# Start-up order of the gather tables: column staging, node splitting, the first one-hot gathers and the relative-index chunks

A Trainium2 kernel in raw Bass, reviewed for correctness before it was run.

## The reference

~~~python
import numpy as np
import jax
import jax.numpy as jnp
def _softmax(x, axis=-1):
    return jax.nn.softmax(x, axis=axis)
def _gelu(x):
    return jax.nn.gelu(x, approximate=True)
def _silu(x):
    return jax.nn.silu(x)
def _sigmoid(x):
    return jax.nn.sigmoid(x)
def _layernorm(x, axis=-1, eps=1e-05):
    m = jnp.mean(x, axis=axis, keepdims=True)
    v = jnp.var(x, axis=axis, keepdims=True)
    return (x - m) / jnp.sqrt(v + eps)
def _scatter_add(tgt, idx, src, axis=0):
    return tgt.at[idx].add(src)
def _segment_sum(src, seg, n):
    return jax.ops.segment_sum(src, seg, n)
kernel_name = 'mk_gnn_resnorm_d1_gnn_r8_71a1ea'
def setup_inputs(seed: int=0):
    np.random.seed(seed)
    _w = jnp.asarray
    def _rec_inputs():
        import jax
        import jax.numpy as jnp
        _gk = jax.random.key(seed)
        x = 0.0001712 + 1 * jax.random.normal(jax.random.fold_in(_gk, 1), (12500, 16), jnp.float32)
        src = jax.random.randint(jax.random.fold_in(_gk, 2), (400000,), 0, 12500, jnp.int32)
        dst = jnp.minimum((12500 * jax.random.uniform(jax.random.fold_in(_gk, 3), (400000,)) ** 2.0).astype(jnp.int32), 99999)
        _o = jnp.argsort(dst, stable=True)
        src = src[_o]
        dst = dst[_o]
        edge_attr_13 = 2.91757e-06 + 0.999892 * jax.random.normal(jax.random.fold_in(_gk, 12), (400000, 13), jnp.float32)
        return (x, src, dst, edge_attr_13)
    x, src, dst, edge_attr_13 = _rec_inputs()
    def _L0_gnn_setup():
        import jax, jax.numpy as jnp
        import numpy as np
        N = 6250
        E = 100000
        NC = 16
        FDIM = 13
        HID = 32
        NREPEATS = 2
        def _gru_cell(x, h, w_ih, w_hh, b_ih, b_hh):
            gi = x @ w_ih.T + b_ih
            gh = h @ w_hh.T + b_hh
            i_r, i_z, i_n = jnp.split(gi, 3, axis=1)
            h_r, h_z, h_n = jnp.split(gh, 3, axis=1)
            r = jax.nn.sigmoid(i_r + h_r)
            z = jax.nn.sigmoid(i_z + h_z)
            n = jnp.tanh(i_n + r * h_n)
            return (1.0 - z) * n + z * h
        key = jax.random.key(seed)
        ks = jax.random.split(key, 10)
        hx = jax.random.normal(ks[0], (N, NC), dtype=jnp.float32)
        edgefeats = jax.random.normal(ks[1], (E, FDIM), dtype=jnp.float32)
        edge_src = jax.random.randint(ks[2], (E,), 0, N, dtype=jnp.int32)
        edge_dst = jax.random.randint(ks[3], (E,), 0, N, dtype=jnp.int32)
        fnet_w1 = jax.random.normal(ks[4], (FDIM, HID), dtype=jnp.float32) * (1.0 / np.sqrt(FDIM))
        fnet_b1 = jnp.zeros((HID,), dtype=jnp.float32)
        fnet_w2 = jax.random.normal(ks[5], (HID, NC * NC), dtype=jnp.float32) * (0.1 / np.sqrt(HID))
        fnet_b2 = jnp.zeros((NC * NC,), dtype=jnp.float32)
        gru_w_ih = jax.random.normal(ks[6], (3 * NC, NC), dtype=jnp.float32) * (1.0 / np.sqrt(NC))
        gru_w_hh = jax.random.normal(ks[7], (3 * NC, NC), dtype=jnp.float32) * (1.0 / np.sqrt(NC))
        gru_b_ih = jnp.zeros((3 * NC,), dtype=jnp.float32)
        gru_b_hh = jnp.zeros((3 * NC,), dtype=jnp.float32)
        return {'hx': hx, 'edgefeats': edgefeats, 'edge_src': edge_src, 'edge_dst': edge_dst, 'fnet_w1': fnet_w1, 'fnet_b1': fnet_b1, 'fnet_w2': fnet_w2, 'fnet_b2': fnet_b2, 'gru_w_ih': gru_w_ih, 'gru_w_hh': gru_w_hh, 'gru_b_ih': gru_b_ih, 'gru_b_hh': gru_b_hh}
    _L0_gnn_all = _L0_gnn_setup()
    _L0_gnn_in = {k: v for k, v in _L0_gnn_all.items() if k in ('fnet_w1', 'fnet_b1', 'fnet_w2', 'fnet_b2', 'gru_w_ih', 'gru_w_hh', 'gru_b_ih', 'gru_b_hh')}
    del _L0_gnn_all
    return {'x': x, 'src': src, 'dst': dst, 'edge_attr_13': edge_attr_13, 'L0_gnn_fnet_w1': _L0_gnn_in['fnet_w1'], 'L0_gnn_fnet_b1': _L0_gnn_in['fnet_b1'], 'L0_gnn_fnet_w2': _L0_gnn_in['fnet_w2'], 'L0_gnn_fnet_b2': _L0_gnn_in['fnet_b2'], 'L0_gnn_gru_w_ih': _L0_gnn_in['gru_w_ih'], 'L0_gnn_gru_w_hh': _L0_gnn_in['gru_w_hh'], 'L0_gnn_gru_b_ih': _L0_gnn_in['gru_b_ih'], 'L0_gnn_gru_b_hh': _L0_gnn_in['gru_b_hh']}
def reference(x, src, dst, edge_attr_13, L0_gnn_fnet_w1, L0_gnn_fnet_b1, L0_gnn_fnet_w2, L0_gnn_fnet_b2, L0_gnn_gru_w_ih, L0_gnn_gru_w_hh, L0_gnn_gru_b_ih, L0_gnn_gru_b_hh):
    import jax
    import jax.numpy as jnp
    def _L0_gnn_ref(hx, edgefeats, edge_src, edge_dst, fnet_w1, fnet_b1, fnet_w2, fnet_b2, gru_w_ih, gru_w_hh, gru_b_ih, gru_b_hh):
        import jax, jax.numpy as jnp
        import numpy as np
        N = 6250
        E = 100000
        NC = 16
        FDIM = 13
        HID = 32
        NREPEATS = 2
        def _gru_cell(x, h, w_ih, w_hh, b_ih, b_hh):
            gi = x @ w_ih.T + b_ih
            gh = h @ w_hh.T + b_hh
            i_r, i_z, i_n = jnp.split(gi, 3, axis=1)
            h_r, h_z, h_n = jnp.split(gh, 3, axis=1)
            r = jax.nn.sigmoid(i_r + h_r)
            z = jax.nn.sigmoid(i_z + h_z)
            n = jnp.tanh(i_n + r * h_n)
            return (1.0 - z) * n + z * h
        n_nodes, nc = hx.shape
        w = jax.nn.relu(edgefeats @ fnet_w1 + fnet_b1) @ fnet_w2 + fnet_b2
        W = w.reshape(-1, nc, nc)
        deg = jax.ops.segment_sum(jnp.ones((edge_dst.shape[0],), hx.dtype), edge_dst, num_segments=n_nodes)
        inv_deg = 1.0 / jnp.maximum(deg, 1.0)
        for _ in range(NREPEATS):
            xj = hx[edge_src]
            m = jnp.einsum('ei,eio->eo', xj, W)
            agg = jax.ops.segment_sum(m, edge_dst, num_segments=n_nodes)
            agg = agg * inv_deg[:, None]
            hx = _gru_cell(agg, hx, gru_w_ih, gru_w_hh, gru_b_ih, gru_b_hh)
        return hx
    x = _layernorm(x + _L0_gnn_ref(x, edge_attr_13, src, dst, L0_gnn_fnet_w1, L0_gnn_fnet_b1, L0_gnn_fnet_w2, L0_gnn_fnet_b2, L0_gnn_gru_w_ih, L0_gnn_gru_w_hh, L0_gnn_gru_b_ih, L0_gnn_gru_b_hh), axis=-1)
    return x
_drawn_inputs = setup_inputs
def setup_inputs(seed=0):
    import zlib
    import numpy as np
    out = dict(_drawn_inputs(seed))
    spreads = {'L0_gnn_fnet_b1': (0.0, 2.0),
     'L0_gnn_fnet_b2': (0.0, 0.1),
     'L0_gnn_gru_b_ih': (0.0, 0.1),
     'L0_gnn_gru_b_hh': (0.0, 0.1)}
    factors = {'edge_attr_13': 3.022, 'L0_gnn_fnet_w1': 3.017}
    for name, (base, spread) in spreads.items():
        noise = np.random.default_rng([zlib.crc32(name.encode()), seed]).standard_normal(out[name].shape)
        drawn = base * np.exp(spread * noise) if base else spread * noise
        out[name] = jnp.asarray(drawn.astype(out[name].dtype))
    for name, factor in factors.items():
        out[name] = (out[name] * factor).astype(out[name].dtype)
    return out
~~~

## The kernel before

This version passed the check below.

Parts that the change does not touch are left out, as marked.

~~~python
from contextlib import ExitStack
import concourse.bass as bass
from concourse import mybir
P = 128
BANK = 512
F32 = mybir.dt.float32
I32 = mybir.dt.int32
U32 = mybir.dt.uint32
ALU = mybir.AluOpType
ACT = mybir.ActivationFunctionType
AX_X = mybir.AxisListType.X
WIN = 10
SPAN = 144
XWIN = 64
TPB = 16
BPS = 4
TPS = TPB * BPS
HT = BPS * 2
HPS = TPS // HT
TSETS = 2
TQ = TPB // TSETS
STEPS_OF = HPS // TSETS
BPR = 2
GROUPS = 8
CNT = 32
SPLIT = 3
AHEAD = 2 * BPS
CHUNK = 12
LN_EPS = 1e-5
BY_PE = ((3, 3, 3, 3, 3, 3, 3, 3), (3, 3, 3, 4, 3, 3, 3, 4))
LEAD = 4
DUO = 2
DUOS = TQ // DUO
ROW32 = 32
LOOP_PAIRS = 7
GT = [max(r[k] for r in BY_PE) for k in range(HPS)]
TG = sum(GT)
SOURCES = [max(GT[k] for k in range(m, HPS, 2)) for m in range(2)]
SLOTS = max(GT)
PICKED = 2560
PARTS = 2
LOW_BITS = 12
AR = 28
KB = 4
WHOLE = 3
TAIL = 64
CUT = 320
SIDE = 64
# ... lines 49 to 53 left out
def gnn_program(nc, x, x_t, src_tiles, src_pe_rows, src_pe_cols, dst_rows, dst_tiles, ef_t, w1_diag, w2_io, w2_oi,
                gates, gate_b, mix_w, out):
    N, C = x.shape
    NSUP = dst_rows.shape[0]
    SE = TPS * P
    EFR = ef_t.shape[1]
    HA = w2_oi.shape[0]
    HID = HA - 1
    WC = C * C
    CA = C + 1
    EDGE_TILES = 3125
    NBLK = NSUP * BPS
    NR = NBLK // BPR
    TPR = TPB * BPR
    NT = NSUP * TPS
    PAIRS = NSUP // 2
    FILL_ROWS = ROW32 - DUO * WIN
    HEAD = P * WHOLE * AR
    TAIL_FULL = (N - HEAD) // AR
    ROUNDS = 2
    NS, RP, JN = 4, 98, 4
    GW = RP * JN
    GN = NS * GW
    HALF = GW // 2
    DEG_ROWS = GROUPS * NS * 2
    RJ = NS * JN
    LAST_P = (N - (GROUPS - 1) * GN - (NS - 1) * GW) // JN
    ZW = 218
# ... lines 82 to 87 left out
    def is_real(s, at):
        return not isinstance(s, int) or s * TPS + (at % BPS) * TPB + at // BPS < EDGE_TILES
    def ring(rnd, i, par):
        whole = rnd * NSUP + par
        return whole % 2, i + (whole // 2 + 1)
    def pool_places(rnd, s, k):
        made = 0 if isinstance(s, int) and s == 0 else BY_PE[rnd][k]
        return [at for at in range(k * HT, (k + 1) * HT - made) if is_real(s, at)]
    def landed(rnd, i, par, k):
# ... lines 97 to 100 left out
        first = len(pool_places(rnd, 0, k)) - usual if par == 0 else 0
        last = len(pool_places(rnd, NSUP - 1, k)) - usual if isinstance(i, int) and i == PAIRS else 0
        return i * (16 * usual) + 16 * (earlier + usual + first + last)
    def keys_use(rnd, i, par):
# ... lines 105 to 113 left out
    table2 = nc.dram_tensor("h_rows", [GROUPS * GN, C], F32, kind="Internal").ap()
    meta_d = nc.dram_tensor("meta_d", [2, NBLK], I32, kind="Internal").ap()
    base_d = nc.dram_tensor("base_d", [NR, TPR], F32, kind="Internal").ap()
    low_d = nc.dram_tensor("low_d", [NR, BPR], F32, kind="Internal").ap()
    key_d = nc.dram_tensor("key_d", [NSUP, TG * P], I16, kind="Internal").ap()
    h_d = nc.dram_tensor("h_d", [NSUP, P, TPS * HA], F32, kind="Internal").ap()
    shift_d = nc.dram_tensor("shift_d", [TQ, NR, 2 * BPR], F32, kind="Internal").ap()
    with ExitStack() as ctx:
        def sb(name, shape, dt=F32):
            return ctx.enter_context(nc.sbuf_tensor(name, shape, dt))
        def ps(name, shape):
            return ctx.enter_context(nc.psum_tensor(name, shape, F32))
        def sem(name):
            return ctx.enter_context(nc.semaphore(name))
# ... lines 128 to 147 left out
        perm = sb("perm", [NR, TQ, 2 * BPR])
        meta_w = sb("meta_w", [NR, 2, BPR], I32)
        meta = sb("meta", [1, 2 * NBLK + NSUP], I32)
        idx = sb("idx", [P, 2, TPS], I32)
        ef = sb("ef", [EFR, 2, HPS, P])
        h_sb = sb("h_sb", [P, 2, TPS, HA])
# ... lines 154 to 158 left out
        pev = shared[:, 0:C * TPB * WIN].rearrange("p (i t n) -> p i t n", i=C, n=WIN)
        near_tmp, far_tmp = (shared[:, lo:lo + CHUNK * TPB] for lo in (PICKED + 3 * C * AR, PICKED + 3 * C * AR + CHUNK * TPB))
        picked = shared[:, PICKED:PICKED + SLOTS * C * AR].rearrange("p (m c a) -> p m c a", m=SLOTS, a=AR)
        agg_sb = sb("agg_sb", [P, TSETS, DUOS, ROW32])
# ... lines 163 to 177 left out
        keys = sb("keys", [P, 2, TG * P], I16)
        at_pe = sb("at_pe", [P, NSUP * TG], I16)
        parts = sb("parts", [P, WHOLE * PARTS + 1, AR * C], F32R)
        src_hot = [sb(f"src_hot{m}", [P, KB, SOURCES[m] * P], F32R) for m in range(2)]
        neg_key = sb("neg_key", [P, KB])
        at_hot = sb("at_hot", [P, TG, AR])
        stat_all = sb("stat_all", [P, 2, GROUPS, RJ])
        dst_nat = acc_all[:, 0:TPR * P].bitcast(I32)
        rest = acc_all[0:NR, (2 * TPR + 32) * P:(2 * TPR + 32) * P + 5 * TPR]
        lo_hi = rest[:, 0:2 * TPR].rearrange("s (k t) -> s k t", k=2)
        over, far = (rest[:, m * TPR:(m + 1) * TPR] for m in (2, 3))
        far_i = rest[:, 4 * TPR:5 * TPR].bitcast(I32)
        stat = stat_all[0:RP]
        low_b = stat_all[:].rearrange("p k q j -> p (k q j)")[:, 0:NBLK]
        base_b = mh[:]
        dst_sb = rel[:].bitcast(I32)
        counts = ef[:].rearrange("r a k e -> r (a k e)")
        deg_two = counts[0:DEG_ROWS, 0:2 * HALF].rearrange("k (m w) -> k m w", m=2)
# ... lines 196 to 208 left out
        tail_part = parts[:, PARTS * WHOLE]
        key_row, src_col, key_col = (
            acc_all[0:p, (TPR + m) * P:(TPR + m) * P + w] for p, m, w in
            ((2 * NSUP, 20, TG * P // 2), (P, 36, NSUP * TG), (P, 48, NSUP * TG)))
        whole_row = fan[:].rearrange("p k a b c -> p (k a b c)")[0:2 * NSUP, 0:TG * P // 2]
        whole_col = acc_all[:, (TPR + 20) * P:(TPR + 20) * P + NSUP * TG]
        key_out = src_row.bitcast(I16)[:, 0:TG * P // 2]
        rz_q = spare[:, 0:4 * GW].rearrange("p (k m w) -> p k m w", k=2, m=2)
# ... lines 217 to 238 left out
        I_R, I_Z, I_N, H_R, H_Z, H_N = range(6)
# ... lines 240 to 272 left out
        s_src = sem("s_src")
        s_src_col = sem("s_src_col")
        s_staged = sem("s_staged")
        s_key = sem("s_key")
        s_key_d = sem("s_key_d")
        s_keys = [sem(f"s_keys{k}") for k in range(2)]
        s_node = sem("s_node")
        s_parts = sem("s_parts")
        s_at_hot = sem("s_at_hot")
        s_src_far = sem("s_src_far")
# ... lines 283 to 339 left out
        NET_LOADS = 2 + BPS
        LANES = ((0, WIN), (WIN, WIN), (2 * WIN, WIN), (3 * WIN, ROW32 - 3 * WIN))
        LANE_LOADS = len(LANES) * DUOS - 1
        GRU_LOADS = 3
        SIDES = 3 * NS
        SIDE_FROM, SIDE_EACH = 2, 2
        FILLED_NET = 1
        FILLED_TAIL = 2
        NODE_LOADS = (5, 3)
# ... lines 349 to 371 left out
        def for_supers(eng, emit, many=1):
# ... lines 373 to 381 left out
            emit(PAIRS, 0)
        def is_first(i, par):
            return isinstance(i, int) and i == 0 and par == 0
        def is_last(i):
            return isinstance(i, int) and i == PAIRS
        def wait_pos(eng, s, value):
            if not (isinstance(value, int) and value <= 0):
                eng.wait_ge(s, value)
        @block.sync
        def _(sp):
# ... lines 392 to 410 left out
            for rnd in range(ROUNDS):
                def emit(i, par, rnd=rnd):
                    sup = 2 * i + par
                    done = rnd * NSUP + sup - 1
                    buf, _ = ring(rnd, i, par)
                    wait_pos(sp, s_super, done)
                    sp.dma_start(idx[:, buf, :], src_tiles[bass.ds(sup * P, P), :]).then_inc(s_idx[buf], 16)
                    if is_last(i) and rnd == 0:
                        sp.dma_start(h_of, x_t).then_inc(s_mh, 16)
                    if is_first(i, par) and rnd == 0:
                        sp.dma_start(src_row.bitcast(I32), src_pe_rows).then_inc(s_src, 16)
                        sp.wait_ge(s_dst_nat, 16)
                    if rnd == 0:
                        if is_first(i, par):
                            sp.dma_start(ef[:, buf], ef_t[bass.ds(sup, 1)].rearrange("a r k e -> r (a k) e")).then_inc(
                                s_ef[buf], 16)
                        if not is_last(i):
                            wait_pos(sp, s_h, sup * HPS)
                            sp.dma_start(ef[:, 1 - buf], ef_t[bass.ds(sup + 1, 1)].rearrange("a r k e -> r (a k) e")).then_inc(
                                s_ef[1 - buf], 16)
                    if is_first(i, par) and rnd == 0:
                        sp.dma_start(head_f[0],
                                     x[0:HEAD, :].rearrange("(p n) c -> p (n c)", p=P)).then_inc(s_node, 16)
                        sp.wait_ge(s_fill, FILLED_TAIL)
                        for lo in (0, TAIL):
                            sp.dma_start(tail_f[0][lo:lo + TAIL_FULL, :],
                                         x[HEAD:HEAD + TAIL_FULL * AR, :].rearrange("(p n) c -> p (n c)", n=AR)).then_inc(
                                             s_node, 16)
                            sp.dma_start(tail_f[0][lo + TAIL_FULL:lo + TAIL_FULL + 1, 0:(N - HEAD - TAIL_FULL * AR) * C],
                                         x[HEAD + TAIL_FULL * AR:N, :].rearrange("(p n) c -> p (n c)", p=1)).then_inc(
                                             s_node, 16)
                        sp.dma_start(src_col.bitcast(I32), src_pe_cols).then_inc(s_src_col, 16)
                        sp.wait_ge(s_key, 1)
                        sp.dma_start(key_d.rearrange("s (h w) -> (s h) w", h=2), key_out).then_inc(s_key_d, 16)
                        sp.wait_ge(s_key_d, 16)
                    if not is_last(i):
                        wait_pos(sp, s_src_hot, pe_total(rnd) if is_first(i, par) else pe_count(rnd, sup, 0))
                        if is_first(i, par) and rnd > 0:
                            sp.wait_ge(s_rz_sum, NS * rnd)
                        sp.dma_start(keys[:, 1 - buf, :],
                                     key_d[bass.ds(sup + 1, 1), :].to_broadcast([P, TG * P])).then_inc(
                                         s_keys[1 - buf], 16)
                    if rnd == 0 and isinstance(i, int) and i == 0 and par == 1:
                        loads_of_later()
                    if rnd == 0 and not is_first(i, par):
                        sp.wait_ge(s_relu, sup * HPS)
                        sp.dma_start(h_d[bass.ds(sup - 1, 1)].rearrange("a p w -> p (a w)"),
                                     h_sb[:, 1 - buf].rearrange("p t k -> p (t k)")).then_inc(s_h_out[1 - buf], 16)
                    if rnd == 0 and isinstance(i, int) and i == 0 and par == 1:
                        sp.wait_ge(s_staged, 1)
                        for lo, many in ((0, SIDE), (SIDE, CNT + 1)):
                            sp.dma_start(acc_all[lo:lo + many, :].rearrange("a (n w) -> a n w", w=ZW),
                                         agg_t[0:many, 1].rearrange("a b c -> a (b c)")[:, 0:ZW].unsqueeze(1)
                                         .to_broadcast([many, (N + SPAN) // ZW, ZW])).then_inc(s_acc, 16)
                    if rnd > 0:
                        if is_first(i, par):
                            sp.wait_ge(s_h_out[0], 16 * (PAIRS + 1))
                            sp.wait_ge(s_h_out[1], 16 * PAIRS)
                        sp.wait_ge(s_p, done * HPS)
                        if isinstance(i, int) and i == 0 and par == 1:
                            sp.wait_ge(s_parts, rnd + 1)
                        sp.dma_start(h_sb[:, buf].rearrange("p t k -> p (t k)"),
                                     h_d[bass.ds(sup, 1)].rearrange("a p w -> p (a w)")).then_inc(s_h_in[buf], 16)
                    if is_first(i, par) and rnd > 0:
                        sp.wait_ge(s_g, pe_total(rnd))
                        sp.wait_ge(s_table, 16 * NS * rnd)
                        sp.dma_start(head_f[1],
                                     table2[0:HEAD, :].rearrange("(p n) c -> p (n c)", p=P)).then_inc(s_node, 16)
                        for lo in (0, TAIL):
                            sp.dma_start(tail_f[1][lo:lo + TAIL, :],
                                         table2[HEAD:HEAD + TAIL * AR, :].rearrange("(p n) c -> p (n c)", n=AR)).then_inc(
# ... lines 482 to 504 left out
        def _(pool):
# ... lines 506 to 521 left out
            for rnd in range(ROUNDS):
# ... lines 523 to 525 left out
                def emit(i, par, rnd=rnd, rows_of=rows_of):
# ... lines 527 to 530 left out
                    for k in range(HPS):
                        if not (rnd == 0 and isinstance(i, int) and i == 0):
                            wait_pos(pool, s_p, (rnd * NSUP + sup) * HPS + (k - LEAD + 1))
                            pool.nop(nofuse=True)
# ... lines 535 to 553 left out
        def _(act):
# ... lines 555 to 580 left out
            def src_hots(rnd, i, par, s, k):
# ... lines 582 to 587 left out
                else:
                    wait_pos(act, s_g, pe_count(rnd, s, 0) - (1 - k) * (0 if isinstance(s, int) and s == 1 else BY_PE[rnd][HPS - 1]))
                for kb in range(KB):
                    act.activation(src_hot[k % 2][:, kb, 0:some * P], keys[:, buf, first * P:(first + some) * P],
# ... lines 592 to 627 left out
            for rnd in range(ROUNDS):
                def emit(i, par, rnd=rnd):
                    sup = rnd * NSUP + 2 * i + par
                    buf, _ = ring(rnd, i, par)
                    for k in range(HPS):
                        if k == 0 and not is_last(i):
                            src_hots(rnd, i + par, 1 - par, 2 * i + par + 1, 0)
                        if k == 0 and not is_first(i, par):
                            keep_agg(sup - 1)
                        if k > 0 and k + 1 < HPS and not is_last(i):
                            src_hots(rnd, i + par, 1 - par, 2 * i + par + 1, k + 1)
                        keep_products(sup, k)
                        if is_last(i) and k >= SIDE_FROM:
                            keep_sides(rnd, k)
                        if rnd == 0 and not is_last(i):
                            if k == 0:
                                wait_pos(act, s_h_out[1 - buf], 16 * (i + par))
                            relu(sup + 1, 1 - buf, k)
                        if k == 2 and not is_first(i, par):
                            keep_turned(sup - 1, 1 - buf)
                        if not is_last(i) and k == 0:
                            src_hots(rnd, i + par, 1 - par, 2 * i + par + 1, 1)
                for_supers(act, emit)
# ... lines 651 to 680 left out
        def _(pe):
            pe.wait_ge(s_net, 16 * NET_LOADS)
            def hidden(rnd, i, par, sup, k):
# ... lines 684 to 687 left out
                pe.matmul(ps_h[:, 0:HT * HA], ef[:, buf, k, :], w1_sb[:],
                          start=True, stop=True).then_inc(s_h, 1)
            def gather_rows(rnd, s, k):
                for j, (n, _, _) in enumerate(pe_tiles(rnd, k)):
                    pe.wait_ge(s_src_hot, pe_count(rnd, s, n) + 1)
                    if isinstance(s, int) and s == 1 and slot_free(rnd, k, j) < 0:
                        wait_pos(pe, s_picked, pe_total(rnd))
                    else:
# ... lines 696 to 758 left out
                    gate(side_banks[m % 3], (H_R, H_Z, H_N)[g], h_of, c).then_inc(s_side, 1)
            for k in range(HPS):
                hidden(0, 0, 0, 0, k)
            pe.wait_ge(s_ident, 1)
            tiles_x = pe.alloc_register("tiles_x")
            pe.reg_mov(tiles_x, 0)
            sums_x = pe.alloc_register("sums_x")
            pe.reg_mov(sums_x, 0)
            for rnd in range(ROUNDS):
                if rnd > 0:
                    pe.wait_ge(s_rows, NS * rnd)
                def emit(i, par, rnd=rnd):
                    s = 2 * i + par
                    sup = rnd * NSUP + s
                    buf, _ = ring(rnd, i, par)
                    if rnd == 0:
                        pe.wait_ge(s_relu, (sup + 1) * HPS)
                    else:
                        pe.wait_ge(s_h_in[buf], 16 * (i + 1))
                    for k in range(HPS):
                        products(sup, buf, k)
                        if not is_first(i, par):
                            if k == 0:
                                pe.wait_ge(s_super, sup)
                                own_sums(rnd, sup - 1, 1 - buf, 1)
                                aggregate(sup - 1)
                            if k == 2:
                                pe.wait_ge(s_sums, TSETS * sup)
                                turn(sup - 1)
                            if k - 4 in range(visits(rnd)):
                                scatter(rnd, sup - 1, 1 - buf, k - 4)
                        if k == 6:
                            if not is_first(i, par):
                                pe.wait_ge(s_add, sup * BPS)
                            own_sums(rnd, sup, buf, 0)
                        if rnd == 0 and not is_last(i):
                            hidden(rnd, i + par, 1 - par, sup + 1, k)
                        if not is_last(i):
                            if is_first(i, par) and k == 0:
                                pe.wait_ge(s_parts, rnd + 1)
                            gather_rows(rnd, s + 1, k)
                        elif k >= SIDE_FROM:
                            side_gates(rnd, k)
                    if is_first(i, par) and rnd == 0:
                        pe.wait_ge(s_more, 1)
                    more = pe.value_load(meta[0:1, bass.ds(s + 2 * NBLK, 1)],
                                         min_val=0, max_val=N // XWIN + 1)
                    with pe.If(more > 0):
                        with pe.Fori(0, BPS) as b:
                            n_x = pe.value_load(meta[0:1, bass.ds(s * BPS + b + NBLK, 1)],
                                                min_val=0, max_val=N // XWIN + 1)
                            with pe.If(n_x > 0):
                                with pe.Fori(0, TPB):
                                    pe.reg_add(tiles_x, tiles_x, 1)
                                    pe.wait_ge(s_stage_x, tiles_x)
                                    pe.matmul(ps_x[0:HA, 0:P], h_x[:], ident[:],
                                              start=True, stop=True).then_inc(s_turn_x, 1)
                                    pe.wait_ge(s_ht_x, tiles_x)
                                    pe.matmul(ps_x[:, P:P + WC], h_xt[:], w2_sb[:],
                                              start=True, stop=True).then_inc(s_w_x, 1)
                                    with pe.Fori(0, n_x):
# ... lines 820 to 889 left out
        def _(dve):
# ... lines 891 to 905 left out
            dve.memset(hot_sb[:], 0.0)
            def key_of(key, src, whole):
                link(dve.tensor_scalar(whole.bitcast(I32), src.bitcast(I32), 0.5, 1.0 / AR, ALU.add, ALU.mult))
                link(dve.tensor_scalar(key, whole.bitcast(I32), float(AR), None, ALU.mult))
                link(dve.tensor_tensor(whole, src.bitcast(I32), key, ALU.subtract))
                link(dve.tensor_scalar(whole, whole, 0.0, float(AR), ALU.is_lt, ALU.mult))
                link(dve.tensor_tensor(key, key, whole, ALU.subtract))
            dve.wait_ge(s_src, 16)
            key_of(key_row, src_row, whole_row)
            dve.tensor_copy(key_out, key_row).then_inc(s_key, 1)
            dve.wait_ge(s_dst_nat, 16)
            by_tile = dst_nat[0:NR, :].rearrange("s (t e) -> s t e", t=TPR)
# ... lines 918 to 925 left out
            dve.tensor_tensor(by_block(shift[:]), by_block(lo_hi[:, 0, :]), low_t,
                              ALU.subtract).then_inc(s_tab, 1)
            dve.tensor_tensor(by_block(far), by_block(lo_hi[:, 1, :]), low_t,
                              ALU.subtract).then_inc(s_tab, 1)
            dve.tensor_tensor(over, lo_hi[:, 1, :], lo_hi[:, 0, :], ALU.subtract).then_inc(s_tab, 1)
            dve.wait_ge(s_tab, 6)
            dve.tensor_scalar(low_less[:], low[:], -float(XWIN), None, ALU.add)
            link(dve.tensor_scalar(base[:], shift[:], float(XWIN), None, ALU.add))
            link(dve.scalar_tensor_tensor(out=base[:], in0=shift[:], scalar=float(SPAN - WIN) + 0.5, in1=base[:],
                                          op0=ALU.is_ge, op1=ALU.mult))
            link(dve.tensor_tensor(base[:], lo_hi[:, 0, :], base[:], ALU.subtract))
            dve.drain().then_inc(s_base, 1)
            dve.tensor_copy(perm[:].rearrange("s q (b j) -> s b j q", j=TSETS),
# ... lines 939 to 952 left out
            dve.drain().then_inc(s_tab, 1)
            def split_nodes(rnd):
                dve.wait_ge(s_node, 16 * sum(NODE_LOADS[:rnd + 1]))
                def upper_of(whole):
                    upper = upper_f[rnd][:, 0:whole.shape[1]]
                    link(dve.tensor_scalar(upper.bitcast(U32), whole.bitcast(U32), LOW_BITS, LOW_BITS,
                                           ALU.logical_shift_right, ALU.logical_shift_left))
                    return upper
                for lo in range(0, WHOLE * AR * C, CUT):
                    hi = min(lo + CUT, WHOLE * AR * C)
                    whole = head_f[rnd][:, lo:hi]
                    upper = upper_of(whole)
                    dve.tensor_copy(head_part[0][:, lo:hi], upper)
                    link(dve.tensor_tensor(head_part[1][:, lo:hi], whole, upper, ALU.subtract))
                for lo in range(0, AR * C, CUT):
                    hi = min(lo + CUT, AR * C)
                    whole = tail_f[rnd][:, lo:hi]
                    upper = upper_of(whole)
                    dve.tensor_copy(tail_part[0:TAIL, lo:hi], upper[0:TAIL])
                    link(dve.tensor_tensor(tail_part[TAIL:P, lo:hi], whole[TAIL:P], upper[TAIL:P], ALU.subtract))
                dve.drain().then_inc(s_parts, 1)
            split_nodes(0)
            dve.wait_ge(s_dst, 16)
            dve.wait_ge(s_base_b, 32)
            def relative(lo, hi):
                def cut(t):
                    return t[:, lo * TPB:hi * TPB]
                def in_tiles(t):
                    return t.rearrange("p (b t) -> p b t", t=TPB)
                w = (hi - lo) * TPB
                near_of, more = near_tmp[:, 0:w], far_tmp[:, 0:w]
                link(dve.tensor_tensor(near_of, cut(dst_sb), cut(base_b), ALU.subtract))
                link(dve.tensor_tensor(in_tiles(more), in_tiles(cut(base_b)),
                                       low_b[:, lo:hi].unsqueeze(2).to_broadcast([P, hi - lo, TPB]), ALU.subtract))
                link(dve.scalar_tensor_tensor(out=more, in0=near_of, scalar=float(WIN) - 0.5, in1=more,
                                              op0=ALU.is_ge, op1=ALU.mult))
                link(dve.tensor_tensor(cut(rel).rearrange("p (s t b) -> p s b t", t=TPB, b=BPS),
                                       near_of.rearrange("p (s b t) -> p s b t", t=TPB, b=BPS),
                                       more.rearrange("p (s b t) -> p s b t", t=TPB, b=BPS), ALU.add))
            relative(0, AHEAD)
            def columns_of_tiles():
                dve.wait_ge(s_src_col, 16)
                key_of(key_col, src_col, whole_col)
                dve.tensor_tensor(at_pe[:], src_col.bitcast(I32), key_col, ALU.subtract).then_inc(s_staged, 1)
                dve.wait_ge(s_staged, 1)
            def places_of_tiles():
                dve.wait_ge(s_meta, 16)
                dve.tensor_reduce(meta[0:1, 2 * NBLK:2 * NBLK + NSUP],
                                  meta[0:1, NBLK:2 * NBLK].rearrange("a (s b) -> a s b", b=BPS), AX_X,
                                  ALU.max).then_inc(s_more, 1)
                dve.wait_ge(s_more, 1)
                dve.wait_ge(s_slot, 16 * TQ)
                dve.wait_ge(s_lane, 16 * LANE_LOADS)
                link(dve.tensor_scalar(slot_of[:], slot_of[:], lane[:, 0:1], None, ALU.add))
            dve.wait_ge(s_iota, 2)
            dve.wait_ge(s_ident, 1)
            by_duo = ident[:].rearrange("p (q w) -> p q w", w=ROW32)[:, :, 0:DUO * WIN].rearrange("p q (u n) -> p u q n", u=DUO)
            in_duo = spread_of[:].rearrange("p (u q) -> p u q", u=DUO)
            link(dve.tensor_reduce(in_duo, by_duo, AX_X, ALU.add))
            dve.tensor_reduce(mask[:], in_duo, AX_X, ALU.add)
            dve.tensor_tensor(fold[:], ident[:, 0:BPS * C], ident[:, BPS * C:2 * BPS * C], ALU.add)
            link(dve.tensor_copy(iota_ps, iota[:]))
            tiles_x = dve.alloc_register("tiles_x")
            dve.reg_mov(tiles_x, 0)
            sums_x = dve.alloc_register("sums_x")
# ... lines 1018 to 1028 left out
            def spread(rnd, i, par, sup, k):
# ... lines 1030 to 1032 left out
                dve.wait_ge(s_xg[buf][k], landed(rnd, i, par, k))
                if not is_first(i, par):
                    dve.wait_ge(s_xg_pe, pe_count(rnd, 2 * i + par, sum(BY_PE[rnd][:k + 1])))
                dve.tensor_tensor(fan[:, k % 2],
# ... lines 1037 to 1055 left out
            def rows_hot(rnd, s):
                wait_pos(dve, s_picked, pe_count(rnd, s, 0))
                dve.tensor_tensor(at_hot[:], iota_ps[:, 0:AR].unsqueeze(1).to_broadcast([P, TG, AR]),
                                  at_pe[:, bass.ds(s * TG, TG)].unsqueeze(2).to_broadcast([P, TG, AR]),
                                  ALU.is_equal).then_inc(s_at_hot, 1)
            def pick_rows(rnd, s, k, js):
# ... lines 1062 to 1074 left out
                                  ALU.add).then_inc(s_xg_pe, many)
            def places(rnd, s):
                wait_pos(dve, s_sc, scattered(rnd, s, 0) - 1)
                dve.tensor_tensor(place[:], iota_ps.unsqueeze(1).to_broadcast([P, 2 * BPS, SPAN]),
                                  slot_of[:, bass.ds(s * 2 * BPS, 2 * BPS)].unsqueeze(2).to_broadcast(
                                      [P, 2 * BPS, SPAN]),
                                  ALU.is_equal).then_inc(s_place, 1)
            def add_windows(rnd, s, sup, pair):
                for b in (2 * pair, 2 * pair + 1):
                    start = dve.value_load(meta[0:1, bass.ds(s * BPS + b, 1)], min_val=0, max_val=N)
                    if b % 2 == 0:
                        dve.wait_ge(s_sc, scattered(rnd, s, b))
                    wait_pos(dve, s_add, sup * BPS + b)
                    window = acc_all[side(rnd, b), bass.ds(start, SPAN)]
                    dve.tensor_tensor(window, window, ps_window(rnd, b), ALU.add).then_inc(s_add, 1)
            for rnd in range(ROUNDS):
                if rnd > 0:
                    dve.wait_ge(s_zero, (NS + 1) * rnd)
                    link(dve.tensor_copy(iota_ps, iota[:]))
                one_hots(rnd, 0, 0)
                def emit(i, par, rnd=rnd):
                    s = 2 * i + par
                    sup = rnd * NSUP + s
                    buf, _ = ring(rnd, i, par)
                    for k in range(HPS):
                        spread(rnd, i, par, sup, k)
                        if k % 2 == 0:
                            keep_hots(k // 2)
                        elif k + 1 < HPS:
                            one_hots(rnd, s, (k + 1) // 2)
                        elif not is_last(i):
                            one_hots(rnd, s + 1, 0)
                        if k in (5, 6) and not is_first(i, par):
                            add_windows(rnd, s - 1, sup - 1, k - 5)
                        if k == 7:
                            keep_own(rnd, sup, buf, 0)
                        if k > 0:
                            if not is_last(i):
                                pick_rows(rnd, s + 1, k - 1, (0, 1))
                        elif not is_first(i, par):
                            pick_rows(rnd, s, HPS - 1, (0, 1))
                        if k == 1 and not is_first(i, par):
                            keep_own(rnd, sup - 1, 1 - buf, 1)
                        if k > 0:
                            if not is_last(i):
                                pick_rows(rnd, s + 1, k - 1, (2, 3))
                                keep_rows(rnd, s + 1, 1 - buf, k - 1)
                        elif not is_first(i, par):
                            pick_rows(rnd, s, HPS - 1, (2, 3))
                            keep_rows(rnd, s, buf, HPS - 1)
                        if is_first(i, par) and k == 0 and rnd == 0:
                            columns_of_tiles()
                        if not is_last(i) and k == 0:
                            rows_hot(rnd, s + 1)
                        if is_first(i, par) and k == 0 and rnd > 0:
                            split_nodes(rnd)
                        if rnd == 0 and isinstance(i, int) and i == 0:
                            lo = AHEAD + (par * HPS + k) * CHUNK
                            if lo < NBLK:
                                relative(lo, min(NBLK, lo + CHUNK))
                        if not is_first(i, par):
                            if k == 2:
                                places(rnd, s - 1)
                    if is_first(i, par) and rnd == 0:
                        places_of_tiles()
                        dve.wait_ge(s_acc, 32)
                    more = dve.value_load(meta[0:1, bass.ds(s + 2 * NBLK, 1)],
                                          min_val=0, max_val=N // XWIN + 1)
                    with dve.If(more > 0):
                        if rnd == 0:
                            dve.wait_ge(s_relu, (sup + 1) * HPS)
                        else:
                            dve.wait_ge(s_h_in[buf], 16 * (i + 1))
                        dve.wait_ge(s_p, (sup + 1) * HPS)
                        dve.memset(rel_x[:], 0.0)
                        dve.drain()
                        with dve.Fori(0, BPS) as b:
                            n_x = dve.value_load(meta[0:1, bass.ds(s * BPS + b + NBLK, 1)],
# ... lines 1153 to 1194 left out
                if rnd == ROUNDS - 1:
# ... lines 1196 to 1198 left out
                    dve.tensor_tensor(xrows, xrows, stat[:, 0].unsqueeze(3).to_broadcast([RP, GROUPS, RJ, C]),
                                      ALU.subtract)
                last, (last_buf, _) = rnd * NSUP + NSUP - 1, ring(rnd, PAIRS, 0)
                places(rnd, NSUP - 1)
# ... lines 1203 to 1230 left out
                def new_h(c):
                    t, z, n, h = rz_q[:, c % 2, 0], rz_q[:, c % 2, 1], t_q[:, c % 2], h_of[:, c * GW:(c + 1) * GW]
                    dve.wait_ge(s_n, rnd * NS + c + 1)
                    link(dve.tensor_tensor(t, h, n, ALU.subtract))
                    link(dve.tensor_tensor(t, t, z, ALU.mult))
                    dve.tensor_tensor(h, n, t, ALU.add).then_inc(s_new, 1)
# ... lines 1237 to 1283 left out
def kernel(x, src, dst, edge_attr_13, L0_gnn_fnet_w1, L0_gnn_fnet_b1, L0_gnn_fnet_w2, L0_gnn_fnet_b2,
# ... lines 1285 to 1290 left out
    N, C = x.shape
    E, FD = edge_attr_13.shape
    HID = L0_gnn_fnet_w1.shape[1]
    HA = HID + 1
    SE = TPS * P
    NSUP = -(-E // SE)
# ... lines 1297 to 1324 left out
    arrays = {
# ... lines 1326 to 1328 left out
        "src_pe_rows": lay(src_pe.reshape(2 * NSUP, TG * P // 2)),
        "src_pe_cols": lay(src_pe.transpose(2, 0, 1).reshape(P, NSUP * TG)),
        "dst_rows": lay(dst_p.reshape(NSUP, SE)),
        "dst_tiles": lay(dst_p.reshape(-1, P).T),
# ... lines 1333 to 1337 left out
        "gate_b": lay(np.tile(np.concatenate([np.asarray(b).reshape(3, C) for b in
# ... lines 1339 to 1342 left out
    aps = {k: nc.dram_tensor("in_" + k, a.shape, mybir.dt.from_np(a.dtype), kind="ExternalInput").ap()
           for k, a in arrays.items()}
    out = nc.dram_tensor("out_0", (N, C), F32, kind="ExternalOutput").ap()
# ... lines 1346 to 1349 left out
~~~

## The change

The change lets PE begin the one-hot row gathers for super 1 sooner in each round. The column indices are loaded and staged before the node table is split. The split for round 1 moves ahead of the first super, and PE runs the first `gather_rows` before its first `products`. To relieve the vector engine in super 0, the remaining `relative` chunks move from supers 0 and 1 to supers 1 and 2. Extra waits on `s_key` and `s_parts` are added; the one on `s_parts` replaces the ordering that the old program order gave.

~~~diff
--- before.py
+++ after.py
@@ -428,8 +428,9 @@
                             wait_pos(sp, s_h, sup * HPS)
                             sp.dma_start(ef[:, 1 - buf], ef_t[bass.ds(sup + 1, 1)].rearrange("a r k e -> r (a k) e")).then_inc(
                                 s_ef[1 - buf], 16)
                     if is_first(i, par) and rnd == 0:
+                        sp.dma_start(src_col.bitcast(I32), src_pe_cols).then_inc(s_src_col, 16)
                         sp.dma_start(head_f[0],
                                      x[0:HEAD, :].rearrange("(p n) c -> p (n c)", p=P)).then_inc(s_node, 16)
                         sp.wait_ge(s_fill, FILLED_TAIL)
                         for lo in (0, TAIL):
@@ -438,9 +439,8 @@
                                              s_node, 16)
                             sp.dma_start(tail_f[0][lo + TAIL_FULL:lo + TAIL_FULL + 1, 0:(N - HEAD - TAIL_FULL * AR) * C],
                                          x[HEAD + TAIL_FULL * AR:N, :].rearrange("(p n) c -> p (n c)", p=1)).then_inc(
                                              s_node, 16)
-                        sp.dma_start(src_col.bitcast(I32), src_pe_cols).then_inc(s_src_col, 16)
                         sp.wait_ge(s_key, 1)
                         sp.dma_start(key_d.rearrange("s (h w) -> (s h) w", h=2), key_out).then_inc(s_key_d, 16)
                         sp.wait_ge(s_key_d, 16)
                     if not is_last(i):
@@ -457,8 +457,9 @@
                         sp.dma_start(h_d[bass.ds(sup - 1, 1)].rearrange("a p w -> p (a w)"),
                                      h_sb[:, 1 - buf].rearrange("p t k -> p (t k)")).then_inc(s_h_out[1 - buf], 16)
                     if rnd == 0 and isinstance(i, int) and i == 0 and par == 1:
                         sp.wait_ge(s_staged, 1)
+                        sp.wait_ge(s_parts, 1)
                         for lo, many in ((0, SIDE), (SIDE, CNT + 1)):
                             sp.dma_start(acc_all[lo:lo + many, :].rearrange("a (n w) -> a n w", w=ZW),
                                          agg_t[0:many, 1].rearrange("a b c -> a (b c)")[:, 0:ZW].unsqueeze(1)
                                          .to_broadcast([many, (N + SPAN) // ZW, ZW])).then_inc(s_acc, 16)
@@ -775,8 +776,11 @@
                         pe.wait_ge(s_relu, (sup + 1) * HPS)
                     else:
                         pe.wait_ge(s_h_in[buf], 16 * (i + 1))
                     for k in range(HPS):
+                        if is_first(i, par) and k == 0:
+                            pe.wait_ge(s_parts, rnd + 1)
+                            gather_rows(rnd, s + 1, k)
                         products(sup, buf, k)
                         if not is_first(i, par):
                             if k == 0:
                                 pe.wait_ge(s_super, sup)
@@ -793,11 +797,10 @@
                             own_sums(rnd, sup, buf, 0)
                         if rnd == 0 and not is_last(i):
                             hidden(rnd, i + par, 1 - par, sup + 1, k)
                         if not is_last(i):
-                            if is_first(i, par) and k == 0:
-                                pe.wait_ge(s_parts, rnd + 1)
-                            gather_rows(rnd, s + 1, k)
+                            if not (is_first(i, par) and k == 0):
+                                gather_rows(rnd, s + 1, k)
                         elif k >= SIDE_FROM:
                             side_gates(rnd, k)
                     if is_first(i, par) and rnd == 0:
                         pe.wait_ge(s_more, 1)
@@ -970,8 +973,15 @@
                     upper = upper_of(whole)
                     dve.tensor_copy(tail_part[0:TAIL, lo:hi], upper[0:TAIL])
                     link(dve.tensor_tensor(tail_part[TAIL:P, lo:hi], whole[TAIL:P], upper[TAIL:P], ALU.subtract))
                 dve.drain().then_inc(s_parts, 1)
+            def columns_of_tiles():
+                dve.wait_ge(s_key, 1)
+                dve.wait_ge(s_src_col, 16)
+                key_of(key_col, src_col, whole_col)
+                dve.tensor_tensor(at_pe[:], src_col.bitcast(I32), key_col, ALU.subtract).then_inc(s_staged, 1)
+                dve.wait_ge(s_staged, 1)
+            columns_of_tiles()
             split_nodes(0)
             dve.wait_ge(s_dst, 16)
             dve.wait_ge(s_base_b, 32)
             def relative(lo, hi):
@@ -989,13 +999,8 @@
                 link(dve.tensor_tensor(cut(rel).rearrange("p (s t b) -> p s b t", t=TPB, b=BPS),
                                        near_of.rearrange("p (s b t) -> p s b t", t=TPB, b=BPS),
                                        more.rearrange("p (s b t) -> p s b t", t=TPB, b=BPS), ALU.add))
             relative(0, AHEAD)
-            def columns_of_tiles():
-                dve.wait_ge(s_src_col, 16)
-                key_of(key_col, src_col, whole_col)
-                dve.tensor_tensor(at_pe[:], src_col.bitcast(I32), key_col, ALU.subtract).then_inc(s_staged, 1)
-                dve.wait_ge(s_staged, 1)
             def places_of_tiles():
                 dve.wait_ge(s_meta, 16)
                 dve.tensor_reduce(meta[0:1, 2 * NBLK:2 * NBLK + NSUP],
                                   meta[0:1, NBLK:2 * NBLK].rearrange("a (s b) -> a s b", b=BPS), AX_X,
@@ -1091,8 +1096,10 @@
                 if rnd > 0:
                     dve.wait_ge(s_zero, (NS + 1) * rnd)
                     link(dve.tensor_copy(iota_ps, iota[:]))
                 one_hots(rnd, 0, 0)
+                if rnd > 0:
+                    split_nodes(rnd)
                 def emit(i, par, rnd=rnd):
                     s = 2 * i + par
                     sup = rnd * NSUP + s
                     buf, _ = ring(rnd, i, par)
@@ -1121,16 +1128,12 @@
                                 keep_rows(rnd, s + 1, 1 - buf, k - 1)
                         elif not is_first(i, par):
                             pick_rows(rnd, s, HPS - 1, (2, 3))
                             keep_rows(rnd, s, buf, HPS - 1)
-                        if is_first(i, par) and k == 0 and rnd == 0:
-                            columns_of_tiles()
                         if not is_last(i) and k == 0:
                             rows_hot(rnd, s + 1)
-                        if is_first(i, par) and k == 0 and rnd > 0:
-                            split_nodes(rnd)
-                        if rnd == 0 and isinstance(i, int) and i == 0:
-                            lo = AHEAD + (par * HPS + k) * CHUNK
+                        if rnd == 0 and isinstance(s, int) and s in (1, 2):
+                            lo = AHEAD + ((s - 1) * HPS + k) * CHUNK
                             if lo < NBLK:
                                 relative(lo, min(NBLK, lo + CHUNK))
                         if not is_first(i, par):
                             if k == 2:
~~~

## The check

The check is the build for the chip, then a run in the instruction-level simulator with its race detector on. The run must end, and the outputs must be finite and agree with the reference within bounds. The ways it can end:

A. it passes
B. a data race: two accesses to the same memory (SBUF, PSUM or DRAM) that nothing orders, a PSUM bank conflict among them
C. a semaphore race: a wait that different increments can meet, or an increment or clear that is not ordered with a wait and can change what the wait sees
D. deadlock or hang: instructions wait on each other for ever, whether the build finds the cycle, the simulator stops, or the run times out
E. NaN or inf turns up in an output or on the way
F. wrong values: finite, but they differ from the reference by more than the check allows
G. a read of memory that was never written or still holds another tile's data, or an access out of bounds
H. the build refuses the kernel: no space, an operand or instruction that the hardware rules do not allow, or a check of the builder such as low-precision accumulation
I. the chip stops the program with an error

## The review, before the run

**Scratch inside `acc_all`.** This is the first risk, because staging now runs while node loads may be in flight.
- With TPR = 32, `key_row` is columns 6656–8320 and `whole_col` is 6656–7930, so they alias. The new `dve.wait_ge(s_key, 1)` covers it, since `s_key` fires on the copy that last reads `key_row`.
- `src_col` is 8704–9978, `key_col` is 10240–11514 and `rest` starts at 12288. These are disjoint.
- `head_f[0]` and `tail_f[0]` are defined in omitted lines. SP loaded both before waiting on `s_key` in the passing version, so they cannot overlap `key_row`, and hence not `whole_col`.
- `src_col` was loaded right behind them without a wait, so it is disjoint from them too.
- Only `key_col` against `head_f[0]`/`tail_f[0]` is not proved. The spacing of the offsets (20, 36, 48) suggests that they lie below unit 20.

**Zero fill of `acc_all`.** `s_staged` used to come after `split_nodes(0)`; now it comes before. The added `sp.wait_ge(s_parts, 1)` restores the order against the split's reads. The fill also reads `agg_t`. If another engine clears `agg_t`, some transitive ordering through the later `s_iota`/`s_ident` waits is lost. That code is not shown.

**SP progress.** The `src_col` load follows only `s_dst_nat` and the `ef` loads, so DVE's wait on `s_src_col` closes no cycle. `split_nodes(0)` waits for 80, which is five loads of 16.

**Round 1 split.** It waits for 16·(5+3) = 128. Before those loads SP waits on `s_g`, `s_table`, `s_p` and `s_h_out`, all met by round-0 work. Nothing there needs DVE to enter super 0 of round 1.
- PE's old reads of `parts` are ordered through `s_g`.
- Sizes 1344 + 448 + 320 = 2112 = 64·33 fit one `h_sb` buffer exactly. The kept `s_parts` wait at `par == 1` protects its reload.

**PE order.** `gather_rows(rnd, 1, 0)` needs `s_parts` and the first `src_hots`. ACT issues that `src_hots` before `keep_products(sup, 0)`, so it does not wait for the product now behind the gather. If the second gather needs a freed PSUM slot, the pick is at DVE's k = 1. With two `fan` buffers, the spreads for k = 0 and 1 should not need this super's products. Pool, with LEAD = 4, is not blocked for those steps either. No cycle found.

**PSUM.** The first gather can now overlap DVE's `iota_ps` write. In steady state `rows_hot` already reads `iota_ps` beside gathers, so it should sit in another bank. In round 1, `s_src_hot` and `s_parts` follow ACT's and DVE's work on the GRU banks.

**Relative chunks.** NBLK = 196 and AHEAD = 8, leaving 188 blocks. Sixteen chunks of 12 cover them over two supers.
- The first need is super 2's hots, at s = 1, k = 7. Blocks 8–11 are ready at s = 1, k = 0. Later supers stay ahead.
- `near_tmp`/`far_tmp` occupy 3904–4288, inside `picked` slot 3 (3904–4352). Round 0 has three gathers per step, so slot 3 should be idle.
- `base_b` is `mh`, which appears to be refilled only at the last super. `low_b` is in `stat_all`, used at the end.

**Least trusted place.** `isinstance(s, int) and s in (1, 2)` needs pair 1 to be emitted with a Python integer on DVE. If the loop in `for_supers` begins at pair 1, the s = 2 chunks vanish and blocks 104–195 keep raw destination bits, giving wrong values. The body is omitted. LOOP_PAIRS = 7 and PAIRS = 24 leave 23 = 3·7 + 2 pairs, which fits two extra pairs unrolled at the front. The switch from testing `i` to testing `s` looks informed.

Numerics and dtypes are unchanged; the same operations run in another order.

Chances: A 63%, B 11%, C 2%, D 5%, E 1%, F 14%, G 2%, H 1%, I 1%.

Forecast: A.

## The result

The version passed the check. It also gave the right result on a Trainium2 chip.

## An earlier try

An earlier version of this change failed with a data race:

~~~text
RaceCondition: Single-core race (core 0)
WRITE(acc_all) without proper synchronization with prior op READ(acc_all) which is DVE instruction #42, but this WRITE is only synchronized with DVE instructions through #39. The current op is SDMA packets on HWDGE queue of SP (qSPDynamicHW) engines 0,1,2,3,4,5,6,7,8,9,10,11,12,13,14,15 (#45 on engine 0).
Prior Instruction I-24770 : DVE TensorTensor out=[dt.float32r@parts_set+1344:[[3136, 128], [1, 320]]] in=[dt.float32@acc_all_set+4096:[[12644, 128], [1, 320]], dt.float32@acc_all_set+5888:[[12644, 128], [1, 320]]] op=AluOpType.subtract  update:S[s_link]++1
Current Instruction I-107 :  SP DMACopy wait:S[s_staged]>=1 out=[dt.float32@acc_all_set:[[12644, 64], [218, 58], [1, 218]]] in=[dt.float32@agg_t_set+264:[[528, 64], [0, 58], [1, 218]]] queue=qSPDynamicHW mode=Copy oob_is_err=True cce_op=AluOpType.bypass single_packet=False ant_dge_precooked=False  update:S[s_acc]+=16
~~~

From that version to this one:

~~~diff
--- before.py
+++ after.py
@@ -452,18 +452,19 @@
                                          s_keys[1 - buf], 16)
                     if rnd == 0 and isinstance(i, int) and i == 0 and par == 1:
                         loads_of_later()
                     if rnd == 0 and not is_first(i, par):
                         sp.wait_ge(s_relu, sup * HPS)
                         sp.dma_start(h_d[bass.ds(sup - 1, 1)].rearrange("a p w -> p (a w)"),
                                      h_sb[:, 1 - buf].rearrange("p t k -> p (t k)")).then_inc(s_h_out[1 - buf], 16)
                     if rnd == 0 and isinstance(i, int) and i == 0 and par == 1:
                         sp.wait_ge(s_staged, 1)
+                        sp.wait_ge(s_parts, 1)
                         for lo, many in ((0, SIDE), (SIDE, CNT + 1)):
                             sp.dma_start(acc_all[lo:lo + many, :].rearrange("a (n w) -> a n w", w=ZW),
                                          agg_t[0:many, 1].rearrange("a b c -> a (b c)")[:, 0:ZW].unsqueeze(1)
                                          .to_broadcast([many, (N + SPAN) // ZW, ZW])).then_inc(s_acc, 16)
                     if rnd > 0:
                         if is_first(i, par):
                             sp.wait_ge(s_h_out[0], 16 * (PAIRS + 1))
                             sp.wait_ge(s_h_out[1], 16 * PAIRS)
                         sp.wait_ge(s_p, done * HPS)
~~~

## Which parts matter

Each of these was run through the same check:

- the change without its part at lines 442 to 461 (from `sp.dma_start(src_col.bitcast(I32), src_pe_cols).then_inc(s_src_col, 16`) of the kernel before: failed with a data race ("RaceCondition: Single-core race (core 0) / WRITE(acc_all) without proper synchronization with prior op WRITE(acc_all) that updates s_src_col to 16, but this WRITE only waited on s_src_col >= 0. Both are SDMA packets (numbered per (queue, engine) ring, over the whole run, in the order their producers registered them): prior is packets on HWDGE queue of SP (qSPDynamicHW) engines 0,1,2,3,4,5,6,7,8,9,10,11,12,13,14,15 (#4 on engine 0); current is packets on HWDGE queue of SP (qSPDynamicHW) engines 0,1,2,3,4,5,6,7,8,9,10,11,12,13,14,15 (#10 on engine 0): same")
- the change without its part at lines 797 to 974 (from `if is_first(i, par) and k == 0:`) of the kernel before: read memory that it had not written, or went out of bounds ("RuntimeError: Attempt to read data for sbuf tensor at_pe (id: 49) accessed memory that's uninitialized")
- the change without its part at lines 993 to 997 (from `def columns_of_tiles():`) of the kernel before: passed the check

## Why

The change moves the staging, the split and the first gather. Where a shifted meaning is shown to matter, at `s_staged`, an added wait on `s_parts` replaces what was lost.

**Zero fill of `acc_all`.** This is the riskiest place, and a run decides it. SP's fill covers 58·218 = 12644 columns, the whole row. In the kernel before, `s_staged` was raised in super 0, after `split_nodes(0)`, so waiting on it also covered the split's reads. Now `columns_of_tiles()` stands in front of `split_nodes(0)`, and `s_staged` says nothing about the split.

The earlier try kept only that wait and raced. The fill was "only synchronized with DVE instructions through #39", and the unordered read was #42. The split's first chunk is a shift, a copy and a subtract. If #39 is the staging instruction that raises `s_staged`, the subtract is #42. Its output at `parts_set+1344` agrees, since WHOLE·AR·C = 1344. `sp.wait_ge(s_parts, 1)` repairs it, because `dve.drain().then_inc(s_parts, 1)` follows every read of the split.

**The `src_col` load.** It must move, not be copied. The run without lines 442 to 461 kept the old load beside the new one. It failed as a write against a write "that updates s_src_col to 16". The packet numbers #4 and #10 leave five between them, which agrees with the five node loads. That run also lacked the `s_parts` wait, but its report names the two loads.

**Staging must happen before `rows_hot`.** The run without lines 797 to 974 lost the new definition and call, while the old ones were still deleted. It also kept PE's old first `gather_rows` beside the new one, but its report names `at_pe`. `at_pe` was then never written, and the run stopped with "sbuf tensor at_pe (id: 49) accessed memory that's uninitialized". Keeping the old definition at lines 993 to 997 passed, since it only redefines a function that is not called again.

**Scratch places.** The race report puts `head_f[0]` at column 4096 and the split's upper scratch at 5888 to 6208. With 1344 columns, `head_f[0]` ends at 5440, so it is clear of `whole_col` (6656 to 7930), `src_col` (8704 to 9978) and `key_col` (10240 to 11514). `tail_f[0]` probably fills 5440 to 5888.

`whole_col` shares columns with `key_row`, and `dve.wait_ge(s_key, 1)` orders the two. No run removed that wait alone. Earlier DVE waits such as `dve.wait_ge(s_tab, 6)` may already cover it.

**Relative chunks.** NBLK = 196 and AHEAD = 8. Supers 1 and 2 give 16 chunks of 12, enough for the remaining 188 blocks. Super 2's first blocks (8 to 11) are made at s = 1, k = 0, before `one_hots(rnd, s + 1, 0)` at k = 7. Had pair 1 not been emitted with a Python integer, blocks 104 to 195 would have been left out. The right result shows that it is.

**Round 1.** PE now waits for `s_parts` before its first `products`, and DVE runs `split_nodes(rnd)` before the first super. So the split cannot depend on those products through DVE's order. Moving only PE's part was not run.

The evidence does not settle whether the `s_key` wait is needed, nor the bank layout and aliases in the lines left out. For those it shows that no race was reported and that the result was right.

## On a chip

The version also gave the right result on a Trainium2 chip, so for that run the question is closed; nothing shown gives its speed or results over repeated runs. The Trainium skill's PSUM page says that accesses of two engines that overlap in time in one bank and quadrant can return wrong data or lose writes, and that within a process data and written-bits persist from the previous kernel on the core, so one right run does not cover every timing or starting state.

## The review in hindsight

The forecast was right. The deciding step was to see that `s_staged` "used to come after `split_nodes(0)`; now it comes before", and that "The added `sp.wait_ge(s_parts, 1)` restores the order against the split's reads". The earlier try failed at exactly that place without the line.

The ranking is a matter of judgement. The place of least trust went to `isinstance(s, int) and s in (1, 2)`. The arithmetic there, 23 = 3·7 + 2, fits two extra pairs unrolled at the front, but with the body of `for_supers` left out it could not settle the point. The zero fill, the only ordering that the earlier try got wrong, received one short paragraph.

The review left `key_col` against `head_f[0]`/`tail_f[0]` as "not proved". That was fair, since the offsets stand in lines left out; the race report later supplied the column for `head_f[0]`.

Its statement that `dve.wait_ge(s_key, 1)` covers the shared columns of `whole_col` and `key_row` is correct. Whether the wait is needed was not asked, and no run tells.

## What to carry to other kernels

When the instruction that raises a semaphore moves earlier, a waiter can lose its ordering against the work between the old and new places: list that work, and check for each waiter that depends on it that it still waits on something raised when that work is complete. Here one missing wait of that kind was a race on a buffer reused by a DMA. When a load or a staging step moves, check that it is issued exactly once: two copies raced with each other, and none left a table unwritten.
